# A change to a kernel

A Trainium2 kernel in raw Bass for eight cores. Each change is traced through the code before it is run; then its result is given, and at the end why.

## The inputs

From the reference program:

~~~python
kernel_name = 'mk_xattn_seq_d2_seqx_r4_d8e294'
~~~

The reference program's inputs, by name, type and shape, before any split over the cores:

~~~text
x: float32 [8, 256, 512]
ctx_2048: float32 [8, 256, 512]
L0_xattn_Wq: float32 [32, 256]
L0_xattn_bq: float32 [32]
L0_xattn_Wk: float32 [32, 256]
L0_xattn_bk: float32 [32]
L0_xattn_Wv: float32 [256, 256]
L0_xattn_bv: float32 [256]
L1_xattn_ln1_w: float32 [512]
L1_xattn_ln1_b: float32 [512]
L1_xattn_ln2_w: float32 [512]
L1_xattn_ln2_b: float32 [512]
L1_xattn_maa_x: float32 [512]
L1_xattn_maa_w1: float32 [512, 160]
L1_xattn_maa_w2: float32 [5, 32, 512]
L1_xattn_maa_stack: float32 [1, 5, 512]
L1_xattn_time_decay: float32 [512]
L1_xattn_td_w1: float32 [512, 64]
L1_xattn_td_w2: float32 [64, 512]
L1_xattn_u: float32 [32, 16, 1]
L1_xattn_Wr: float32 [512, 512]
L1_xattn_Wk: float32 [512, 512]
L1_xattn_Wv: float32 [512, 512]
L1_xattn_Wg: float32 [512, 512]
L1_xattn_Wo: float32 [512, 512]
L1_xattn_gn_w: float32 [512]
L1_xattn_gn_b: float32 [512]
L1_xattn_ffn_maa_k: float32 [512]
L1_xattn_ffn_maa_r: float32 [512]
L1_xattn_Wfk: float32 [512, 512]
L1_xattn_Wfr: float32 [512, 512]
L1_xattn_Wfv: float32 [512, 512]
~~~

## The kernel

This version passes the check below. Parts that the changes do not touch are left out, as marked.

~~~python
from contextlib import ExitStack
import concourse.bass as bass
from concourse import mybir
ALU = mybir.AluOpType
ACT = mybir.ActivationFunctionType
AX_X, AX_XY = mybir.AxisListType.X, mybir.AxisListType.XY
F32 = mybir.dt.float32
NCORES = 8
P = 128
TOK, E = 256, 512
NH = 2
T = TOK // NH
NT = E // P
DQ = 32
H, D = 32, 16
SL = E // P
G = D // SL
DM, DD = 32, 64
NMIX = 5
MIX_K, MIX_W, MIX_V, MIX_R, MIX_G = range(NMIX)
ROW = TOK + 1
# ... lines 22 to 28 stand in the diff
CROWS = GP * SL
NCH = SL * G // GP
NS = 6
# ... lines 32 to 34 left out
VECS = ["ln1_w", "ln1_b", "maa_x", "time_decay", "u", "gn_w", "gn_b", "ln2_w", "ln2_b", "ffn_k", "ffn_r"]
# ... lines 36 to 39 left out
CONST_W = MAA0 + NMIX * SL
# ... lines 41 to 49 stand in the diff
FILLS = {"load": 12, "shift": 4, "h": 2}
_INS = ["wqk", "bqk", "ctx", "x", "wv", "consts", "heads", "state", "maa_w1", "maa_w2", "td_w1", "td_w2",
        "Wv", "Wk", "Wr", "Wg", "Wo", "Wfk", "Wfr", "Wfv"]
def xattn_rwkv_kernel(nc, io, out_dram):
    with ExitStack() as ctx:
        def sb(name, *shape):
            return ctx.enter_context(nc.sbuf_tensor(name, list(shape), F32))
        def sem(name):
            return ctx.enter_context(nc.semaphore(name))
        states = sb("states", P, NS, CROWS, T)
# ... lines 60 to 63 left out
        wv = sb("wv", P, NH, TOK)
        consts = sb("consts", P, CONST_W)
        heads = sb("heads", P, HEADS_W)
# ... lines 67 to 74 stand in the diff
        ident = consts[:, IDENT0:IDENT0 + P]
        bv = consts[:, BV0:BV0 + NH]
        vecs = {n: consts[:, VEC0 + i * SL:VEC0 + (i + 1) * SL] for i, n in enumerate(VECS)}
        maa_stack = consts[:, MAA0:MAA0 + NMIX * SL].rearrange("p (f s) -> p f s", s=SL)
# ... lines 79 to 87 left out
        vT = sb("vT", P, NT, TOK)
        exp_T = sb("exp_T", P, NT, E)
        exp_sum = sb("exp_sum", P, E)
        neg_max, row_sum, sum_inv = sb("neg_max", P, NT), sb("row_sum", P, NT), sb("sum_inv", P, NT)
        inv_diag = sb("inv_diag", P, NT, P)
        x_res = sb("x_res", P, NH, E)
        xn = sb("xn", P, NH, E)
# ... lines 95 to 102 stand in the diff
        k_sb, v_sb, gate = (sb(n, P, SL, TOK) for n in ["k_sb", "v_sb", "gate"])
        w_tok1, k_mod = (x[:, :, :].rearrange("p a (c t) -> p (a c) t", t=TOK) for x in (x_in, ctx_in))
# ... lines 105 to 116 stand in the diff
        xn2 = xn
        xc, sx2 = xa, sx
# ... lines 119 to 124 left out
        bank = [ctx.enter_context(nc.psum_tensor(f"bank{i}", [P, 512], F32)) for i in range(8)]
        reduce_bank, head_bank, wo_bank, xcT_bank, fill_bank = bank[3], bank[4], bank[7], bank[6], bank[7]
        decay_bank = (bank[5], bank[1])
        var_of, rstd_of = xcT_bank[:, 0:T], xcT_bank[:, T:2 * T]
# ... lines 129 to 134 left out
        def slots(ps):
            return ps[:, :].rearrange("p (s t) -> p s t", t=T)
        def toks(h):
            return slice(h * T, (h + 1) * T)
# ... lines 139 to 144 left out
        w_qk, ctx_landed, w_bqk, w_v0, w_const, w_heads, w_state, w_mix = (sem(n) for n in [
# ... lines 146 to 148 left out
        spread_ready = sem("spread_ready")
        vrep_landed = [sem(f"vrep{gp}_landed") for gp in range(G // GP)]
        out_stored = sem("out_stored")
        consts_set = sem("consts_set")
# ... lines 153 to 156 left out
        attnT_ready = [sem(f"attnT{n}_ready") for n in range(NT)]
# ... lines 158 to 167 stand in the diff
        tw_ready, rate_ready, decay_ready, first_decay_ready = sem("tw_ready"), sem("rate_ready"), sem("decay_ready"), sem("first_decay_ready")
        w_ready, pair_decay_ready, pair_decay0_ready = sem("w_ready"), sem("pair_decay_ready"), sem("pair_decay0_ready")
        k_ready, v_ready, k_second_ready = sem("k_ready"), sem("v_ready"), sem("k_second_ready")
        k_first0_ready, k_first_ready = sem("k_first0_ready"), sem("k_first_ready")
        gate_ready, gate_w_ready = sem("gate_ready"), sem("gate_w_ready")
        pool_kv_ready, added, pool_added = sem("pool_kv_ready"), sem("added"), sem("pool_added")
        kv_ready, row0_ready, scanned, prod_ready, reduced = (sem(n) for n in [
            "kv_ready", "row0_ready", "scanned", "prod_ready", "reduced"])
        bonus_ready, bonus_filled, bonus_v_ready = sem("bonus_ready"), sem("bonus_filled"), sem("bonus_v_ready")
        uk_ready = sem("uk_ready")
# ... lines 178 to 184 stand in the diff
        shift_diff_ready, shift_filled, sx2_first_ready = sem("shift_diff_ready"), sem("shift_filled"), sem("sx2_first_ready")
# ... lines 186 to 188 left out
        fk1_filled = sem("fk1_filled")
# ... lines 190 to 196 stand in the diff
        KEYS_READY = (2, 3)
        def drained(h, use):
# ... lines 199 to 204 left out
            if use == "m2":
                return (xm_ready[MIX_V], 1) if h > 0 else (slot_mixed, SL)
            if use == "td2" and h == 0:
# ... lines 208 to 215 stand in the diff
            return bank[FRONT_BANKS[h, use]]
        def filled(h, use):
            return AT[h, use] + 1
# ... lines 219 to 225 stand in the diff
            s, gp = divmod(c, G // GP)
            v_rows = vrep[:, gp * GP:(gp + 1) * GP, :, toks(h)].rearrange("p g s t -> p (g s) t")
            k_row = k_mod[:, s, toks(h)].unsqueeze(1).to_broadcast([P, CROWS, T])
            return products_of(h, c)[:, :, :], v_rows, k_row
# ... lines 230 to 234 left out
        def _(sp):
            def load(dst, src, s):
                sp.dma_start(dst, src).then_inc(s, 16)
# ... lines 238 to 243 left out
            load(consts[:], io["consts"], w_const)
            load(w_proj["Wv"][:], io["Wv"], w_landed["Wv"])
# ... lines 246 to 252 stand in the diff
                load(w_proj[n][:], io[n], w_landed[n])
            load(heads[:], io["heads"], w_heads)
# ... lines 255 to 260 left out
            for g in range(G):
                for to in range(G):
                    sp.dma_start(vrep[H * to:H * (to + 1), g, :, toks(1)], v_sb[H * g:H * (g + 1), :, toks(1)]).then_inc(vrep_landed[g // GP], 16)
            for h in range(NH):
                for c, cols in enumerate(FV_COLS):
                    sp.wait_ge(out_ready, h * len(FV_COLS) + c + 1)
# ... lines 267 to 273 stand in the diff
            def fill(n, idle=fill_bank):
# ... lines 275 to 321 left out
            def claim(h, use):
                ps = FRONT_BANKS[h, use]
                before = [u for u in FRONT[:AT[h, use]] if FRONT_BANKS[u] == ps]
                if before:
                    pe.wait_ge(*drained(*before[-1]))
                return bank[ps]
# ... lines 328 to 333 left out
            def front_w1_first():
                pe.wait_ge(w_mix, W_MIX)
                ps = claim(0, "w1")
                for s in range(SL):
# ... lines 338 to 369 stand in the diff
                        if early:
                            last.then_inc(slot_filled, 1)
                        if s == SL - 1:
                            last.then_inc(front_filled, 1)
            def first_values():
                for s in range(SL):
                    pe.wait_ge(values_centred, s + 1)
                    pe.wait_ge(xv_ready, s + 1)
                    for o in range(SL):
# ... lines 379 to 383 left out
                        if s == SL - 1:
                            last.then_inc(front_filled, 1)
            def project(h, use, name, f, outs=range(SL), last_part=True):
# ... lines 387 to 395 stand in the diff
                pe.wait_ge(v_ready, SL)
                ps = claim(0, f"spread{g}")
                for to in range(G):
                    last = mm(ps[H * to:H * (to + 1), :], ident[:, H * g:H * (g + 1)], v_sb[:, :, toks(0)], start=True, stop=True)
                last.then_inc(front_filled, 1)
# ... lines 401 to 414 stand in the diff
                pe.wait_ge(v_ready, SL + 1)
# ... lines 416 to 445 left out
            def back_residual(h):
                if h > 0:
                    pe.wait_ge(xr2_ready, h * SL)
                pe.wait_ge(gate_ready, 1)
                pe.wait_ge(x_mid_ready, h + 1)
# ... lines 451 to 457 stand in the diff
                    pe.wait_ge(normed, SL + s + 1 if h > 0 else SL)
                    last = mm(wo_bank[:, :], yw[:, s, toks(h)], w_tok["Wo"][:, s, :], start=False, stop=(s == SL - 1))
# ... lines 460 to 524 left out
            mix(0, MIX_V, MIX_W, MIX_K, MIX_R)
# ... lines 526 to 542 stand in the diff
            mix(1, MIX_W, MIX_R)
            project(1, "k", "Wk", MIX_K)
# ... lines 545 to 556 stand in the diff
            project(1, "g", "Wg", MIX_G, range(0, 1), last_part=False)
# ... lines 558 to 582 left out
        def _(dve):
# ... lines 584 to 634 left out
            def front_ln(h):
# ... lines 636 to 638 left out
                v.bn_aggr(ln_mv[:, h, :], ln_stat[:, h, :]).then_inc(mv_ready, 1)
                if h == 0:
                    return
# ... lines 642 to 650 stand in the diff
                dve.wait_ge(w_const, 16)
                dve.wait_ge(xa_prev_ready, 1)
                for s in range(SL):
                    now = xa[:, s, h * T + 1:(h + 1) * T + 1]
                    dve.wait_ge(xa_ready, s + 1)
                    v.tensor_tensor(sx[:, s, toks(h)], xa[:, s, h * T:(h + 1) * T], now, ALU.subtract).then_inc(sx_ready, 1)
                    dve.wait_ge(sx_ready, s + 1)
# ... lines 658 to 673 stand in the diff
                    if s in VALUE_SLOT_BANK:
# ... lines 675 to 682 left out
            def first_decay():
                dve.wait_ge(w_ready, 1)
                v.tensor_tensor(pair_decay[:, 0, 0, 1:T1], firsts(w_tok1[:, 0:1, toks(0)])[:, 0, :], seconds(w_tok1[:, 0:1, toks(0)])[:, 0, :], ALU.mult).then_inc(pair_decay0_ready, 1)
                dve.wait_ge(xm_ready[MIX_R], 1)
                dve.wait_ge(pair_decay0_ready, 1)
                v.tensor_copy(decay_rows(0), pair_decay[:, 0, 0, :].unsqueeze(1).to_broadcast([P, SROWS, T1])).then_inc(first_decay_ready, 1)
# ... lines 689 to 706 left out
            def wkv_receptance(h):
# ... lines 708 to 711 left out
                v.tensor_tensor(seconds(ps), seconds(ps), firsts(w_tok1[:, :, toks(h)]), ALU.mult).then_inc(r_mod_ready, 1)
            def wkv_bonus_v(h):
                dve.wait_ge(bonus_filled, h + 1)
                if h > 0:
                    dve.wait_ge(reduced, SL)
                c_row = head_bank[:, 0:T].unsqueeze(1).to_broadcast([P, SL, T])
# ... lines 718 to 731 stand in the diff
                dve.wait_ge(row0_ready, 1 + h * (c // 2 + 1))
                if h * NCH + c < DVE_KV:
# ... lines 734 to 744 left out
            def wkv_prod(h, c, n=1):
# ... lines 746 to 748 left out
                r_row = slots(front_bank(h, "r"))[:, s, :].rearrange("p (m e) -> p m e", e=2).unsqueeze(1).to_broadcast([P, n * CROWS, HT, 2])
                freed = h * NCH + c + n - 1 - NS
                if freed >= 0:
                    dve.wait_ge(reduced, freed // (G // GP) + 1)
                st = pairs[:, c:c + n, :, 0:HT].rearrange("p b r m -> p (b r) m").unsqueeze(3).to_broadcast([P, n * CROWS, HT, 2])
# ... lines 754 to 776 stand in the diff
                        scale.then_inc(normed, 1)
                        continue
# ... lines 779 to 784 stand in the diff
# ... lines 785 to 810 left out
            def back_out(h):
                dve.wait_ge(th_ffn_ready, h + 1)
                for c, cols in enumerate(FV_COLS):
# ... lines 814 to 817 left out
                    v.scalar_tensor_tensor(x_res[:, h, cols], th_ffn[:, h, cols], 0.5, x_res[:, h, cols], ALU.mult, ALU.add).then_inc(out_ready, 1)
            v.memset(ones[:, :], 1.0).then_inc(consts_set, 1)
# ... lines 820 to 825 stand in the diff
# ... lines 826 to 831 left out
# ... lines 832 to 846 stand in the diff
            mix(1, MIX_K)
# ... lines 848 to 860 stand in the diff
            decay_of_pairs(1)
# ... lines 862 to 875 stand in the diff
# ... lines 876 to 894 left out
        def _(act):
# ... lines 896 to 918 left out
            def first_std():
                act.wait_ge(mv_ready, 1)
                a(ln_var[:, 0:1], ln_mv[:, 0, 1:2], ACT.Sqrt, bias=eps_col[:, 0:1]).then_inc(first_std_ready, 1)
            def front_xa(h):
                act.wait_ge(front_filled, filled(h, "xnT"))
# ... lines 924 to 941 stand in the diff
                    act.wait_ge(w_ready, 2)
                a(rate[:, s, :], slots(front_bank(h, "td2"))[:, s, :], ACT.Exp, bias=vecs["time_decay"][:, s:s + 1]).then_inc(rate_ready, 1)
# ... lines 944 to 946 left out
            def td_decay(h, s):
                n = h * SL + s
                act.wait_ge(pair_decay_ready, h + 1)
                if n == 1:
                    act.wait_ge(k_second_ready, KEYS_READY[0])
# ... lines 952 to 966 stand in the diff
                    act.wait_ge(front_filled, filled(0, f"v{o}"))
                    a(v_sb[:, o, toks(0)], front_bank(0, f"v{o}")[:, 0:T], ACT.Copy).then_inc(v_ready, 1)
# ... lines 969 to 973 left out
            def front_gate(h):
                act.wait_ge(front_filled, filled(h, "g"))
                a(gate[:, :, toks(h)], slots(front_bank(h, "g")), ACT.Silu).then_inc(gate_ready, 1)
            def gate_affine(h):
                act.wait_ge(gate_ready, h + 1)
# ... lines 979 to 985 stand in the diff
                act.wait_ge(stat2_ready, h + 1)
                a(x_res[:, h, :], wo_bank[:, :], ACT.Copy).then_inc(x1_ready, 1)
            def back_square(h):
                act.wait_ge(reduced, (h + 1) * SL)
                for q in range(0, SL, PAIR):
# ... lines 991 to 996 stand in the diff
# ... lines 997 to 1022 left out
            def back_kk(h):
# ... lines 1024 to 1029 left out
                for o in range(SL):
                    act.wait_ge(fk1_filled, o + 1)
                    a(kk[h][:, o, :], fk_bank[o][:, 0:T], ACT.Relu).then_inc(relu_ready, 1)
                    act.wait_ge(relu_ready, 1 + o + 1)
                    a(kk[h][:, o, :], kk[h][:, o, :], ACT.Square).then_inc(kk_ready, 1)
            def back_th(h):
                act.wait_ge(fr_filled, h + 1)
                act.wait_ge(weighted, NH)
                a(th_ffn[:, h, :], fr_bank[h][:, :], ACT.Tanh, scale=0.5).then_inc(th_ffn_ready, 1)
            attention_inputs()
            attention_exp(0)
            attention_exp(1)
# ... lines 1042 to 1049 left out
            bring_sqrt()
# ... lines 1051 to 1056 stand in the diff
            td_rate(0, 0)
            td_token(0, slice(0, 1))
            keys(0, "k0", slice(0, 1))
            spread(1)
# ... lines 1061 to 1072 stand in the diff
            td_decay(0, 2)
# ... lines 1074 to 1079 left out
                td_rate(1, s)
# ... lines 1081 to 1091 stand in the diff
            back_x1(0)
# ... lines 1093 to 1106 left out
        def _(pool):
            g_ = nc.gpsimd
# ... lines 1109 to 1118 left out
            def row0(c):
                pool.wait_ge(prod_ready, c + 2)
                g_.tensor_copy(pairs[:, c:c + 2, :, 0], pairs[:, c:c + 2, :, HT]).then_inc(row0_ready, 1)
# ... lines 1122 to 1126 left out
            def products(h, c):
                s, gp = divmod(c, G // GP)
                if h == 0 and s == 0:
                    pool.wait_ge(k_first0_ready, 1)
                    pool.wait_ge(k_second_ready, 1)
                else:
                    pool.wait_ge(k_first_ready, h + 1)
                    pool.wait_ge(k_second_ready, KEYS_READY[h])
                if h == 0:
# ... lines 1136 to 1142 stand in the diff
            def add(h, c):
                pool.wait_ge(pool_kv_ready, h * NCH + c + 1 - DVE_KV)
                if h > 0:
                    pool.wait_ge(row0_ready, 1 + c // 2 + 1)
                g_.tensor_tensor(*add_operands(h, c), ALU.add).then_inc(pool_added, 1)
# ... lines 1148 to 1150 left out
            def first_token():
# ... lines 1152 to 1157 left out
                for i, x in enumerate([xk2, xr2]):
                    g_.tensor_tensor(x[:, :, 0], ffn_first[:, 1 + i, :], xc[:, :, 1], ALU.add).then_inc(first_added, 1)
            def receptance_add():
# ... lines 1161 to 1171 stand in the diff
                g_.tensor_scalar(exp_n[:, n, :], exp_n[:, n, :], sum_inv[:, n:n + 1], 1.0, ALU.mult, ALU.mult).then_inc(attn_ready, 1)
# ... lines 1173 to 1177 left out
            pool.wait_ge(v0_filled, NT)
# ... lines 1179 to 1201 stand in the diff
def kernel(**inputs):
    import numpy as np
# ... lines 1204 to 1206 left out
    def t(name):
        return np.asarray(inputs[name])
    def channels(w, axis):
        shape = w.shape
        w = w.reshape(shape[:axis] + (H, G, SL) + shape[axis + 1:]).swapaxes(axis, axis + 1)
        return w.reshape(shape[:axis] + (P, SL) + shape[axis + 1:])
# ... lines 1213 to 1216 left out
    pre0, pre1 = "L0_xattn_", "L1_xattn_"
# ... lines 1218 to 1221 left out
    arrays = {
        "wqk": np.concatenate([by_partition(t(pre0 + "Wq").T), by_partition(t(pre0 + "Wk").T)], axis=2),
        "bqk": np.concatenate([np.stack([t(pre0 + "bq"), t(pre0 + "bk")], axis=1)] * (P // DQ), axis=0),
        "wv": by_partition(t(pre0 + "Wv").T),
# ... lines 1226 to 1232 stand in the diff
    for n in ["Wo", "Wfr", "Wfv"]:
        arrays[n] = channels(t(pre1 + n).T, 0)
# ... lines 1235 to 1239 left out
    for core in range(NCORES):
        c = context[core]
        states = c[2:2 + D].reshape(H, G, SL * D).swapaxes(0, 1).reshape(P, SL * D)
# ... lines 1243 to 1245 left out
    io = {n: nc.dram_tensor(f"in_{n}", given[0][f"in_{n}"].shape, _mybir.dt.from_np(given[0][f"in_{n}"].dtype), kind="ExternalInput").ap() for n in _INS}
# ... lines 1247 to 1250 left out
~~~

## The check

Each version is built for the chip and then run in the instruction-level simulator with its race detector on. The run must end, and the outputs must be finite and agree with the reference within bounds. A version can fail by a data race, a semaphore race, a deadlock, NaN or inf, wrong values, a read of memory that it has not written, or a refusal by the build. The simulator fills memory that was never written with NaN and refuses most reads of bytes that still belong to an earlier tile.

## Change 1, to the kernel above

~~~diff
--- before.py
+++ after.py
@@ -22,7 +22,7 @@
 HROW = T + 1
 HT = T // 2
 T1 = HT + 1
-DVE_KV = 2
+DVE_KV = 1
 SROWS = 4
 PAIR = 2
 GP = 2
@@ -41,9 +41,9 @@
 HEADS_W = H + 2 * P
 STATE_W = SL * D + 2 * SL
 FRONT_BANKS = {(0, "xnT"): 0, (0, "w1"): 1, (0, "m2"): 2, (0, "m1"): 6, (0, "m0"): 0, (0, "m3"): 5, (0, "v0"): 1, (0, "v1"): 3, (0, "v2"): 4, (0, "v3"): 7,
-               (0, "td1"): 2, (0, "spread0"): 1, (0, "td2"): 2, (0, "k0"): 6, (0, "spread1"): 3, (0, "td2s"): 2, (1, "xnT"): 0, (0, "spread2"): 4, (0, "spread3"): 6,
-               (0, "k"): 1, (0, "w1b"): 6, (1, "w1"): 0, (0, "m4"): 6, (1, "m2"): 2, (1, "m0"): 0, (0, "r"): 7, (1, "v"): 4,
-               (1, "m1"): 2, (1, "m3"): 0, (1, "k"): 3, (1, "td1"): 2, (1, "td2"): 0, (0, "g"): 6, (1, "r"): 2, (1, "m4"): 0, (1, "g"): 0, (0, "fk"): 0}
+               (0, "td1"): 2, (0, "spread0"): 1, (0, "td2"): 2, (0, "k0"): 6, (0, "spread1"): 3, (0, "td2s"): 2, (0, "m4"): 7, (1, "xnT"): 0, (0, "spread2"): 4,
+               (0, "spread3"): 6, (0, "k"): 1, (1, "w1"): 0, (1, "m2"): 2, (1, "m0"): 0, (0, "r"): 7, (1, "v"): 4,
+               (1, "m1"): 2, (1, "m3"): 0, (1, "k"): 3, (1, "td1"): 2, (1, "td2"): 0, (1, "m4"): 6, (0, "g"): 0, (1, "r"): 2, (1, "g"): 0, (0, "fk"): 0}
 FRONT = list(FRONT_BANKS)
 VALUE_SLOT_BANK = {0: 4, 1: 7}
 AT = {use: i for i, use in enumerate(FRONT)}
@@ -67,8 +67,8 @@
         state_in = sb("state_in", P, STATE_W)
         maa_w1 = sb("maa_w1", P, SL, NMIX * DM)
         maa_w2a = sb("maa_w2a", P, SL, P)
-        low_rank = sb("low_rank", DD + DM, SL, P)
-        td_w2, maa_w2b = low_rank[0:DD], low_rank[DD:DD + DM]
+        low_rank = sb("low_rank", DD + DM + 1, SL, P)
+        td_w2, maa_w2b = low_rank[0:DD], low_rank[DD:DD + DM + 1]
         td_w1 = sb("td_w1", P, SL, DD)
         w_proj = {n: sb(n, P, SL, SL, P) for n in ["Wr", "Wk", "Wv", "Wg", "Wfk"]}
         w_tok = {n: sb(n, P, SL, E) for n in ["Wo", "Wfr", "Wfv"]}
@@ -95,8 +95,8 @@
         ln_stat, ln_mv, ln_var, ln_rstd = sb("ln_stat", P, NH, 6), sb("ln_mv", P, NH, 2), sb("ln_var", P, NH), sb("ln_rstd", P, NH)
         xa, sx = sb("xa", P, SL, ROW), sb("sx", P, SL, TOK)
         h_a = sb("h_a", P, TOK)
-        low_act = sb("low_act", DD + DM, TOK)
-        tw, h_b = low_act[0:DD], low_act[DD:DD + DM]
+        low_act = sb("low_act", DD + DM + 1, TOK)
+        tw, h_b = low_act[0:DD], low_act[DD:DD + DM + 1]
         xm = [sb(f"xm{f}", P, SL, T) for f in range(NMIX)]
         xx = xm[MIX_G]
         rate = inv_diag
@@ -105,12 +105,12 @@
         pair_decay = sb("pair_decay", P, NH, SL, T1)
         bonus, bonus_v2 = exp_T[:, 0:2, :].rearrange("p a n -> p (a n)")[:, 0:SL * (T + HT)].rearrange("p (s t) -> p s t", t=T + HT), exp_sum[:, 0:SL * HT].rearrange("p (s t) -> p s t", t=HT)
         xx1 = exp_sum[:, :].rearrange("p (s t) -> p s t", t=T)
-        products_now = sb("products_now", P, CROWS, T)
+        products_now = [sb("products_now", P, CROWS, T)[:, :, :], vT[:, :, :].rearrange("p m (a t) -> p (m a) t", t=T)]
         vrep = sb("vrep", P, G, SL, TOK)
         exp_n = vrep[:, 0:2, :, :].rearrange("p g s t -> p (g s t)").rearrange("p (n m) -> p n m", m=E)
         gate_b = gate
         bonus_v = exp_T[:, 2:4, :].rearrange("p a (c t) -> p (a c) t", t=TOK)
-        sq, rstd = vT, wv[:, 0, :]
+        sq, rstd = xn[:, :, :].rearrange("p a (c t) -> p (a c) t", t=TOK), wv[:, 0, :]
         gate_w, yw = th_ffn[:, :, :].rearrange("p a (c t) -> p (a c) t", t=TOK), bonus_v
         ln2_stat, ln2_mv, ln2_var, ln2_rstd = sb("ln2_stat", P, NH, 6), sb("ln2_mv", P, NH, 2), sb("ln2_var", P, NH), sb("ln2_rstd", P, NH)
         ln2_neg_mean, ln2_shift = sb("ln2_neg_mean", P, 1), sb("ln2_shift", P, 1)
@@ -158,10 +158,10 @@
         attn_filled, x_mid_ready = sem("attn_filled"), sem("x_mid_ready")
         front_filled = sem("front_filled")
         stat_ready, mv_ready, lvar_ready, lrstd_ready, xn_ready = (sem(n) for n in ["stat_ready", "mv_ready", "lvar_ready", "lrstd_ready", "xn_ready"])
-        first_std_ready = sem("first_std_ready")
+        first_std_ready, neg_mean_ready, mean_scaled = sem("first_std_ready"), sem("neg_mean_ready"), sem("mean_scaled")
         xa_prev_ready = sem("xa_prev_ready")
-        xa_ready, sx_ready, sx1_ready, sx1_scaled, xx1_ready = (sem(n) for n in ["xa_ready", "sx_ready", "sx1_ready", "sx1_scaled", "xx1_ready"])
-        xx_ready, ha_ready, hb_ready = sem("xx_ready"), sem("ha_ready"), [sem(f"hb{h}_ready") for h in range(NH)]
+        xa_ready, sx_ready, sx1_ready, xx1_ready = (sem(n) for n in ["xa_ready", "sx_ready", "sx1_ready", "xx1_ready"])
+        xx_ready, ha_ready = sem("xx_ready"), sem("ha_ready")
         mixed = [sem(f"mixed{f}") for f in range(NMIX)]
         xm_ready = [sem(f"xm{f}_ready") for f in range(NMIX)]
         slot_filled, slot_mixed, xv_ready = sem("slot_filled"), sem("slot_mixed"), sem("xv_ready")
@@ -178,7 +178,7 @@
         bonus_cross_ready, r_mod_ready = sem("bonus_cross_ready"), sem("r_mod_ready")
         sq_ready, var_filled, gstd_ready, grstd_ready = (sem(n) for n in ["sq_ready", "var_filled", "gstd_ready", "grstd_ready"])
         weighted, normed, gated, wo_filled, x1_ready = (sem(n) for n in ["weighted", "normed", "gated", "wo_filled", "x1_ready"])
-        gate_b_ready, slot_scaled = sem("gate_b_ready"), sem("slot_scaled")
+        gate_b_ready, slot_scaled, affine_ready = sem("gate_b_ready"), sem("slot_scaled"), sem("affine_ready")
         value_summed, value_mean_ready, values_centred, state_summed = sem("value_summed"), sem("value_mean_ready"), sem("values_centred"), sem("state_summed")
         xr2_scaled = sem("xr2_scaled")
         scaled, ffn_vecs_ready, first_scaled, first_added = sem("scaled"), sem("ffn_vecs_ready"), sem("first_scaled"), sem("first_added")
@@ -190,7 +190,7 @@
         xcT_filled, xc_ready, sx2_ready, xk2_ready, xr2_ready = (sem(n) for n in ["xcT_filled", "xc_ready", "sx2_ready", "xk2_ready", "xr2_ready"])
         relu_ready, kk_ready, fr_filled, th_ffn_ready, fv_filled, gated_ffn, out_ready = (sem(n) for n in [
             "relu_ready", "kk_ready", "fr_filled", "th_ffn_ready", "fv_filled", "gated_ffn", "out_ready"])
-        DRAINED = {"xnT": (xa_ready, SL), "w1": (ha_ready, 1), "w1b": (hb_ready[0], 1), "k0": (k_second_ready, 1), "r": (prod_ready, NCH),
+        DRAINED = {"xnT": (xa_ready, SL), "w1": (ha_ready, 1), "k0": (k_second_ready, 1), "r": (prod_ready, NCH),
                    "td1": (tw_ready, 1), "td2": (rate_ready, SL), "g": (gate_ready, 1), "fk": (relu_ready, 1)}
         DRAINED.update({f"m{f}": (xm_ready[f], 1) for f in range(NMIX)})
         DRAINED.update({f"spread{g}": (spread_ready, g + 1) for g in range(G)})
@@ -208,8 +208,6 @@
                 return rate_ready, 1
             if use == "td2s":
                 return rate_ready, SL
-            if use == "w1" and h > 0:
-                return hb_ready[1], 1
             s, per = DRAINED[use]
             return s, (h + 1) * per
         def front_bank(h, use):
@@ -219,7 +217,8 @@
         def buf(h, c):
             return (h * NCH + c) % NS
         def products_of(h, c):
-            return states[:, c, :, :] if h * NCH + c < DVE_KV else products_now
+            n = h * NCH + c
+            return states[:, c, :, :] if n < DVE_KV else products_now[n % 2]
         def decay_rows(n):
             return decay_bank[n % 2][:, 0:SROWS * T1].rearrange("p (a t) -> p a t", t=T1)
         def kv_operands(h, c):
@@ -246,7 +245,7 @@
             load(state_in[:], io["state"], w_state)
             load(maa_w1[:], io["maa_w1"], w_mix)
             load(maa_w2a[:], io["maa_w2"][0:P, :, :], w_mix)
-            load(maa_w2b, io["maa_w2"][P:P + DM, :, :], w_mix)
+            load(maa_w2b, io["maa_w2"][P:P + DM + 1, :, :], w_mix)
             load(td_w1[:], io["td_w1"], w_mix)
             load(td_w2, io["td_w2"], w_mix)
             for n in ["Wk", "Wr"]:
@@ -267,7 +266,7 @@
                     sp.dma_start(out_dram[toks(h), cols], x_res[:, h, cols]).then_inc(out_stored, 16)
             sp.wait_ge(out_stored, 16 * NH * len(FV_COLS))
         W_MIX = 16 * 5
-        CONSTS_SET = 4
+        CONSTS_SET = 5
         @block.tensor
         def _(pe):
             mm = nc.tensor.matmul
@@ -338,32 +337,19 @@
                     pe.wait_ge(xx_ready, s + 1)
                     last = mm(ps[:, 0:T], maa_w1[:, s, 0:P], xx[:, s, :], start=(s == 0), stop=(s == SL - 1))
                 last.then_inc(front_filled, 1)
-            def front_w1_gate():
-                ps = claim(0, "w1b")
-                for s in range(SL):
-                    last = mm(ps[DD:DD + DM, 0:T], maa_w1[:, s, P:NMIX * DM], xx[:, s, :], start=(s == 0), stop=(s == SL - 1))
-                last.then_inc(front_filled, 1)
             def front_w1(h):
-                pe.wait_ge(w_mix, W_MIX)
                 ps = claim(h, "w1")
-                pe.wait_ge(xx1_ready, 1)
-                for s in range(SL):
-                    mm(ps[:, 0:T], maa_w1[:, s, 0:P], xx1[:, s, :], start=(s == 0), stop=(s == SL - 1))
-                for s in range(SL):
-                    last = mm(ps[DD:DD + DM, T:2 * T], maa_w1[:, s, P:NMIX * DM], xx1[:, s, :], start=(s == 0), stop=(s == SL - 1))
+                for s in range(SL):
+                    pe.wait_ge(xx1_ready, s + 1)
+                    last = mm(ps[:, 0:T], maa_w1[:, s, 0:P], xx1[:, s, :], start=(s == 0), stop=(s == SL - 1))
                 last.then_inc(front_filled, 1)
             def mix(h, *group):
-                if MIX_G in group:
-                    pe.wait_ge(hb_ready[h], 1)
-                else:
-                    pe.wait_ge(ha_ready, h + 1)
-                if h > 0:
-                    pe.wait_ge(hb_ready[1], 1)
+                pe.wait_ge(ha_ready, h + 1)
                 ps = [slots(claim(h, f"m{f}")) for f in group]
                 for s in range(SL):
                     for f, of in zip(group, ps):
                         lo = f * DM % P
-                        w2, hid = (maa_w2a, h_a) if f * DM < P else (maa_w2b, h_b)
+                        w2, hid = maa_w2a, h_a
                         early = (h, f) == (0, MIX_V) and s in VALUE_SLOT_BANK
                         into = bank[VALUE_SLOT_BANK[s]][:, 0:T] if early else of[:, s, :]
                         last = mm(into, w2[lo:lo + DM, s, :], hid[lo:lo + DM, toks(h)], start=True, stop=True)
@@ -387,9 +373,10 @@
                 pe.wait_ge(w_landed[name], 16)
                 pe.wait_ge(xm_ready[f], h + 1 if f != MIX_V else 1)
                 ps = slots(claim(h, use))
+                x = xm[MIX_V] if (h, f) == (1, MIX_G) else xm[f]
                 for o in outs:
                     for s in range(SL):
-                        last = mm(ps[:, o, :], w_proj[name][:, s, o, :], xm[f][:, s, :], start=(s == 0), stop=(s == SL - 1))
+                        last = mm(ps[:, o, :], w_proj[name][:, s, o, :], x[:, s, :], start=(s == 0), stop=(s == SL - 1))
                 if last_part:
                     last.then_inc(front_filled, 1)
             def spread(g):
@@ -401,14 +388,25 @@
             def td_hidden(h):
                 pe.wait_ge(xm_ready[MIX_W], h + 1)
                 ps = claim(h, "td1")
-                for s in range(SL):
-                    last = mm(ps[0:DD, 0:T], td_w1[:, s, :], xm[MIX_W][:, s, :], start=(s == 0), stop=(s == SL - 1))
+                mixing_input = xx if h == 0 else xx1
+                for s in range(SL):
+                    mm(ps[0:DD, 0:T], td_w1[:, s, :], xm[MIX_W][:, s, :], start=(s == 0), stop=(s == SL - 1))
+                    last = mm(ps[DD:DD + DM, 0:T], maa_w1[:, s, P:NMIX * DM], mixing_input[:, s, :], start=(s == 0), stop=(s == SL - 1))
                 last.then_inc(front_filled, 1)
-            def td_out(h, use="td2", slots_of=range(SL)):
+            def first_decay():
+                pe.wait_ge(tw_ready, 1)
+                ps = slots(claim(0, "td2"))
+                mm(ps[:, 0, :], td_w2[:, 0, :], tw[:, toks(0)], start=True, stop=True).then_inc(front_filled, 1)
+            def decay_and_gate(h):
                 pe.wait_ge(tw_ready, h + 1)
-                ps = slots(claim(h, use))
-                for s in slots_of:
-                    last = mm(ps[:, s, :], td_w2[:, s, :], tw[:, toks(h)], start=True, stop=True)
+                use, slots_of = ("td2s", range(1, SL)) if h == 0 else ("td2", range(SL))
+                ps, of_gate = slots(claim(h, use)), slots(claim(h, "m4"))
+                for s in range(SL):
+                    if s in slots_of:
+                        decay = mm(ps[:, s, :], td_w2[:, s, :], tw[:, toks(h)], start=True, stop=True)
+                        if s == SL - 1:
+                            decay.then_inc(front_filled, 1)
+                    last = mm(of_gate[:, s, :], maa_w2b[:, s, :], h_b[:, toks(h)], start=True, stop=True)
                 last.then_inc(front_filled, 1)
             def wkv_bonus(h):
                 pe.wait_ge(w_heads, 16)
@@ -451,7 +449,7 @@
                 mm(wo_bank[:, :], ident, x_res[:, h, :], start=True, stop=False)
             def back_bias(h, slots_of, cols=slice(0, E)):
                 pe.wait_ge(w_landed["Wo"], 16)
-                pe.wait_ge(gate_b_ready, (h + 1) * SL)
+                pe.wait_ge(gate_b_ready, SL)
                 token_sum(wo_bank, gate_b[:, :, toks(h)], w_tok["Wo"], slots_of, False, False, cols)
             def back_wo(h):
                 for s in range(SL):
@@ -526,17 +524,15 @@
             first_values()
             td_hidden(0)
             spread(0)
-            td_out(0, "td2", range(0, 1))
+            first_decay()
             project(0, "k0", "Wk", MIX_K, range(0, 1))
             spread(1)
-            td_out(0, "td2s", range(1, SL))
+            decay_and_gate(0)
             front_xnT(1)
             spread(2)
             spread(3)
             project(0, "k", "Wk", MIX_K, range(1, SL))
-            front_w1_gate()
             front_w1(1)
-            mix(0, MIX_G)
             mix(1, MIX_V, MIX_K)
             project(0, "r", "Wr", MIX_R)
             project(1, "v", "Wv", MIX_V)
@@ -545,12 +541,11 @@
             wkv_bonus(0)
             td_hidden(1)
             wkv_reduce(0, 0)
-            td_out(1)
+            decay_and_gate(1)
             wkv_bonus_out(0)
             project(0, "g", "Wg", MIX_G)
             wkv_reduce(0, 1)
             project(1, "r", "Wr", MIX_R)
-            mix(1, MIX_G)
             wkv_reduce(0, 2)
             wkv_reduce(0, 3)
             back_residual(0)
@@ -642,9 +637,8 @@
                 dve.wait_ge(mv_ready, h + 1)
                 v.tensor_scalar(ln_var[:, h:h + 1], ln_mv[:, h, 1:2], EPS, None, ALU.add).then_inc(lvar_ready, 1)
             def front_ln_apply(h):
-                if h == 0:
-                    dve.wait_ge(first_std_ready, 1)
-                    v.reciprocal(ln_rstd[:, 0:1], ln_var[:, 0:1]).then_inc(lrstd_ready, 1)
+                dve.wait_ge(first_std_ready, 1)
+                v.reciprocal(ln_rstd[:, 0:1], ln_var[:, 0:1]).then_inc(lrstd_ready, 1)
                 dve.wait_ge(lrstd_ready, h + 1)
                 normalise(xn, h, ln_mv[:, h, 0:1], ln_rstd[:, h:h + 1], xn_ready)
             def front_tokens(h):
@@ -658,16 +652,28 @@
                     v.scalar_tensor_tensor(xx[:, s, :], sx[:, s, toks(h)], vecs["maa_x"][:, s:s + 1], now, ALU.mult, ALU.add).then_inc(xx_ready, 1)
             def mix(h, f):
                 if h > 0:
-                    dve.wait_ge(sx1_ready, 1)
+                    dve.wait_ge(sx1_ready, SL)
                 ps = slots(front_bank(h, f"m{f}"))
                 dve.wait_ge(front_filled, filled(h, f"m{f}"))
                 for s in range(SL):
                     v.scalar_tensor_tensor(ps[:, s, :], ps[:, s, :], maa_stack[:, f, s:s + 1], sx[:, s, toks(h)], ALU.add, ALU.mult).then_inc(mixed[f], 1)
                 done = h + 1 if f != MIX_V else 1
                 dve.wait_ge(mixed[f], done * SL)
-                if (h, f) == (1, MIX_G):
-                    dve.wait_ge(front_filled, filled(0, "g"))
                 v.tensor_tensor(xm[f][:, :, :], ps, xa[:, :, h * T + 1:(h + 1) * T + 1], ALU.add).then_inc(xm_ready[f], 1)
+            def mix_gate(h):
+                if h > 0:
+                    dve.wait_ge(sx1_ready, SL)
+                    dve.wait_ge(front_filled, filled(1, "v"))
+                ps = slots(front_bank(h, "m4"))
+                dve.wait_ge(front_filled, filled(h, "m4"))
+                v.tensor_tensor(ps, ps, sx[:, :, toks(h)], ALU.mult).then_inc(mixed[MIX_G], 1)
+                dve.wait_ge(mixed[MIX_G], h + 1)
+                to = xm[MIX_G] if h == 0 else xm[MIX_V]
+                v.tensor_tensor(to[:, :, :], ps, xa[:, :, h * T + 1:(h + 1) * T + 1], ALU.add).then_inc(xm_ready[MIX_G], 1)
+            def second_input():
+                for s in range(SL):
+                    dve.wait_ge(sx1_ready, s + 1)
+                    v.scalar_tensor_tensor(xx1[:, s, :], sx[:, s, toks(1)], vecs["maa_x"][:, s:s + 1], xa[:, s, T + 1:2 * T + 1], ALU.mult, ALU.add).then_inc(xx1_ready, 1)
             def mix_values():
                 x, ps = xm[MIX_V], slots(front_bank(0, "m2"))
                 for s in range(SL):
@@ -718,14 +724,16 @@
                 v.tensor_tensor(bonus_v[:, :, toks(h)], v_sb[:, :, toks(h)], c_row, ALU.mult).then_inc(bonus_v_ready, 1)
                 c_row = head_bank[:, T:T + HT].unsqueeze(1).to_broadcast([P, SL, HT])
                 v.tensor_tensor(bonus_v2[:, :, :], firsts(v_sb[:, :, toks(h)]), c_row, ALU.mult).then_inc(bonus_v_ready, 1)
-            def wkv_kv(h, c):
-                s, gp = divmod(c, G // GP)
+            def first_products():
                 dve.wait_ge(k_second_ready, 1)
                 dve.wait_ge(k_first0_ready, 1)
-                dve.wait_ge(spread_ready, GP * (gp + 1))
-                v.tensor_tensor(*kv_operands(h, c), ALU.mult).then_inc(kv_ready, 1)
+                k_row = k_mod[:, 0, toks(0)].unsqueeze(1).to_broadcast([P, SL, T])
+                dve.wait_ge(spread_ready, 1)
+                v.tensor_tensor(states[:, 0, 0:SL, :], vrep[:, 0, :, toks(0)], k_row, ALU.mult).then_inc(kv_ready, 1)
+                dve.wait_ge(front_filled, filled(0, "spread1"))
+                v.tensor_tensor(states[:, 0, SL:2 * SL, :], slots(front_bank(0, "spread1")), k_row, ALU.mult).then_inc(kv_ready, 1)
             def wkv_add(h, c):
-                dve.wait_ge(kv_ready, c + 1)
+                dve.wait_ge(kv_ready, GP)
                 v.tensor_tensor(*add_operands(h, c), ALU.add).then_inc(added, 1)
             def wkv_scan(h, c):
                 n = h * SL + c // (G // GP)
@@ -754,23 +762,22 @@
                 out = states[:, buf(h, c):buf(h, c) + n, :, :].rearrange("p b r (m e) -> p (b r) m e", e=2)
                 v.tensor_tensor(out, st, r_row, ALU.mult).then_inc(prod_ready, n)
             def back_weight(h):
-                dve.wait_ge(gate_w_ready, (h + 1) * SL)
+                dve.wait_ge(gate_w_ready, SL)
                 dve.wait_ge(reduced, (h + 1) * SL)
                 dve.wait_ge(sq_ready, (h + 1) * SL)
                 v.tensor_tensor(yw[:, :, toks(h)], slots(reduce_bank), gate_w[:, :, toks(h)], ALU.mult).then_inc(weighted, 1)
             def back_scale(h):
                 dve.wait_ge(gstd_ready, h + 1)
+                if h == 0:
+                    v.reciprocal(rstd[:, toks(0)], rstd[:, toks(0)]).then_inc(grstd_ready, 1)
+                    dve.wait_ge(grstd_ready, 1)
+                    r_row = rstd[:, toks(0)].unsqueeze(1).to_broadcast([P, SL, T])
+                    v.tensor_tensor(yw[:, :, toks(0)], slots(reduce_bank), r_row, ALU.mult).then_inc(scaled, 1)
+                    return
                 v.reciprocal(rstd_of, rstd[:, toks(h)]).then_inc(grstd_ready, 1)
                 dve.wait_ge(grstd_ready, h + 1)
-                dve.wait_ge(weighted, h + 1)
-                if h == 0:
-                    r_row = rstd_of.unsqueeze(1).to_broadcast([P, SL, T])
-                    v.tensor_tensor(slots(reduce_bank), yw[:, :, toks(h)], r_row, ALU.mult).then_inc(scaled, 1)
-                    dve.wait_ge(scaled, 1)
-                    dve.wait_ge(gate_b_ready, SL)
-                    v.tensor_tensor(yw[:, :, toks(h)], slots(reduce_bank), gate_b[:, :, toks(h)], ALU.add).then_inc(normed, SL)
-                    return
-                dve.wait_ge(gate_b_ready, NH * SL)
+                dve.wait_ge(weighted, 1)
+                dve.wait_ge(gate_b_ready, SL)
                 for s in range(SL):
                     scale = v.tensor_tensor(yw[:, s, toks(h)], yw[:, s, toks(h)], rstd_of, ALU.mult)
                     if s == 0:
@@ -779,6 +786,10 @@
                     scale.then_inc(slot_scaled, 1)
                     dve.wait_ge(slot_scaled, s)
                     v.tensor_tensor(yw[:, s, toks(h)], yw[:, s, toks(h)], gate_b[:, s, toks(h)], ALU.add).then_inc(normed, 1)
+            def back_gate():
+                dve.wait_ge(gate_ready, 1)
+                dve.wait_ge(affine_ready, SL)
+                v.tensor_tensor(yw[:, :, toks(0)], slots(reduce_bank), gate[:, :, toks(0)], ALU.mult).then_inc(normed, SL)
             def back_ln(h):
                 dve.wait_ge(wo_filled, h + 1)
                 v.bn_stats(ln2_stat[:, h, :], wo_bank[:, :]).then_inc(stat2_ready, 1)
@@ -820,6 +831,7 @@
             v.memset(eps_col[:, :], EPS).then_inc(consts_set, 1)
             v.memset(half_neg[:, :], -0.5).then_inc(consts_set, 1)
             v.memset(pair_decay[:, :, :, 0:1], 0.0).then_inc(consts_set, 1)
+            v.memset(low_act[DD + DM:DD + DM + 1, :], 1.0).then_inc(consts_set, 1)
             dve.wait_ge(consts_set, CONSTS_SET)
             key_weights()
             attention()
@@ -832,15 +844,14 @@
             mix_values()
             mix(0, MIX_W)
             mix(0, MIX_K)
-            front_ln_apply(1)
             mix(0, MIX_R)
             first_decay()
             first_key()
-            wkv_kv(0, 0)
+            first_products()
             wkv_add(0, 0)
             wkv_scan(0, 0)
-            wkv_kv(0, 1)
-            wkv_add(0, 1)
+            second_input()
+            mix_gate(0)
             decay_of_pairs(0)
             wkv_scan(0, 1)
             mix(1, MIX_V)
@@ -848,13 +859,13 @@
             wkv_bonus(0)
             wkv_receptance(0)
             wkv_scan(0, 2)
-            mix(0, MIX_G)
             wkv_scan(0, 3)
             mix(1, MIX_W)
             wkv_prod(0, 0, 2)
             mix(1, MIX_R)
             wkv_bonus_v(0)
             wkv_prod(0, 2, 2)
+            mix_gate(1)
             wkv_scan(0, 4)
             wkv_scan(0, 5)
             wkv_prod(0, 4, 2)
@@ -862,14 +873,13 @@
             wkv_scan(0, 6)
             wkv_scan(0, 7)
             wkv_prod(0, 6, 2)
-            mix(1, MIX_G)
             wkv_bonus(1)
             wkv_receptance(1)
             wkv_scan(1, 0)
             wkv_scan(1, 1)
-            back_weight(0)
             back_scale(0)
             wkv_prod(1, 0, 2)
+            back_gate()
             wkv_scan(1, 2)
             back_ln(0)
             wkv_scan(1, 3)
@@ -924,18 +934,22 @@
                 ps = slots(front_bank(h, "xnT"))
                 for s in range(SL):
                     a(xa[:, s, h * T + 1:(h + 1) * T + 1], ps[:, s, :], ACT.Identity, bias=vecs["ln1_b"][:, s:s + 1], scale=vecs["ln1_w"][:, s:s + 1]).then_inc(xa_ready, 1)
+            def front_apply():
+                act.wait_ge(mv_ready, NH)
+                a(ln2_neg_mean[:, :], ln_mv[:, 1, 0:1], ACT.Copy, scale=-1.0).then_inc(neg_mean_ready, 1)
+                act.wait_ge(neg_mean_ready, 1)
+                act.wait_ge(lrstd_ready, NH)
+                a(ln2_shift[:, :], ln2_neg_mean[:, :], ACT.Copy, scale=ln_rstd[:, 1:2]).then_inc(mean_scaled, 1)
+                act.wait_ge(mean_scaled, 1)
+                a(xn[:, 1, :].rearrange("p (s g h) -> p h g s", s=SL, g=G), x_res[:, 1, :].rearrange("p (h g s) -> p h g s", s=SL, g=G),
+                  ACT.Identity, bias=ln2_shift[:, 0:1], scale=ln_rstd[:, 1:2]).then_inc(xn_ready, 1)
             def front_h(h):
                 act.wait_ge(front_filled, filled(h, "w1"))
                 ps = front_bank(h, "w1")
                 a(h_a[:, toks(h)], ps[:, 0:T], ACT.Tanh).then_inc(ha_ready, 1)
-                if h > 0:
-                    a(h_b[:, toks(h)], ps[DD:DD + DM, T:2 * T], ACT.Tanh).then_inc(hb_ready[1], 1)
-            def front_h_gate():
-                act.wait_ge(front_filled, filled(0, "w1b"))
-                a(h_b[:, toks(0)], front_bank(0, "w1b")[DD:DD + DM, 0:T], ACT.Tanh).then_inc(hb_ready[0], 1)
             def td_hidden(h):
                 act.wait_ge(front_filled, filled(h, "td1"))
-                a(tw[:, toks(h)], front_bank(h, "td1")[0:DD, 0:T], ACT.Tanh).then_inc(tw_ready, 1)
+                a(low_act[0:DD + DM, toks(h)], front_bank(h, "td1")[0:DD + DM, 0:T], ACT.Tanh).then_inc(tw_ready, 1)
             def td_rate(h, s):
                 act.wait_ge(front_filled, filled(h, "td2s" if h == 0 and s > 0 else "td2"))
                 if h > 0:
@@ -952,15 +966,13 @@
                 if n >= 2:
                     act.wait_ge(scanned, (n - 1) * (G // GP) * GP)
                 a(decay_rows(n), pair_decay[:, h, s, :].unsqueeze(1).to_broadcast([P, SROWS, T1]), ACT.Copy).then_inc(decay_ready, 1)
-            def shift_scale():
-                act.wait_ge(sx1_ready, 1)
-                for s in range(SL):
-                    a(xx1[:, s, :], sx[:, s, toks(1)], ACT.Copy, scale=vecs["maa_x"][:, s:s + 1]).then_inc(sx1_scaled, 1)
             def evacuate(h, use, dst, ready):
                 act.wait_ge(front_filled, filled(h, use))
                 a(dst[:, :, toks(h)], slots(front_bank(h, use)), ACT.Copy).then_inc(ready, 1)
             def spread(g):
                 act.wait_ge(front_filled, filled(0, f"spread{g}"))
+                if g == 1:
+                    act.wait_ge(kv_ready, GP)
                 a(vrep[:, g, :, toks(0)], slots(front_bank(0, f"spread{g}")), ACT.Copy).then_inc(spread_ready, 1)
             def first_values():
                 for o in range(SL):
@@ -979,7 +991,7 @@
                 act.wait_ge(front_filled, filled(1, "w1"))
                 for s in range(SL):
                     a(gate_w[:, s, toks(h)], gate[:, s, toks(h)], ACT.Copy, scale=vecs["gn_w"][:, s:s + 1]).then_inc(gate_w_ready, 1)
-                act.wait_ge(gate_w_ready, (h + 1) * SL)
+                act.wait_ge(gate_w_ready, SL)
                 for s in range(SL):
                     a(gate_b[:, s, toks(h)], gate[:, s, toks(h)], ACT.Copy, scale=vecs["gn_b"][:, s:s + 1]).then_inc(gate_b_ready, 1)
             def back_x1(h):
@@ -991,6 +1003,10 @@
                     a(sq[:, q:q + PAIR, toks(h)], slots(reduce_bank)[:, q:q + PAIR, :], ACT.Square).then_inc(sq_ready, PAIR)
             def bring_sqrt():
                 a(wait_col[:, :], eps_col[:, :], ACT.Sqrt)
+            def back_affine():
+                act.wait_ge(scaled, 1)
+                for s in range(SL):
+                    a(slots(reduce_bank)[:, s, :], yw[:, s, toks(0)], ACT.Identity, bias=vecs["gn_b"][:, s:s + 1], scale=vecs["gn_w"][:, s:s + 1]).then_inc(affine_ready, 1)
             def back_gstd(h):
                 act.wait_ge(var_filled, h + 1)
                 a(rstd[:, toks(h)], var_of, ACT.Sqrt, bias=eps_col[:, 0:1]).then_inc(gstd_ready, 1)
@@ -1051,6 +1067,7 @@
             first_std()
             front_xa(0)
             front_h(0)
+            front_apply()
             first_values()
             td_hidden(0)
             spread(0)
@@ -1061,12 +1078,10 @@
             front_xa(1)
             spread(2)
             spread(3)
-            shift_scale()
             for s in range(1, SL):
                 td_rate(0, s)
             td_token(0, slice(1, SL))
             keys(0, "k", slice(1, SL))
-            front_h_gate()
             front_h(1)
             td_decay(0, 1)
             bonus_keys(0, slice(0, SL))
@@ -1081,11 +1096,11 @@
             td_token(1, slice(0, SL))
             td_decay(1, 0)
             front_gate(0)
-            gate_affine(0)
             td_decay(1, 1)
             bring_sqrt()
             back_square(0)
             back_gstd(0)
+            back_affine()
             td_decay(1, 2)
             front_gate(1)
             gate_affine(1)
@@ -1136,7 +1151,7 @@
                     pool.wait_ge(spread_ready, GP * (gp + 1))
                 else:
                     pool.wait_ge(vrep_landed[gp], 16 * GP * G)
-                earlier = h * NCH + c - DVE_KV
+                earlier = h * NCH + c - DVE_KV - 1
                 if earlier > 0:
                     pool.wait_ge(pool_added, earlier)
                 g_.tensor_tensor(*kv_operands(h, c), ALU.mult).then_inc(pool_kv_ready, 1)
@@ -1161,11 +1176,9 @@
                 pool.wait_ge(xr2_scaled, SL)
                 g_.tensor_tensor(xr2[:, :, 1:T], xr2[:, :, 1:T], xc[:, :, 2:T + 1], ALU.add).then_inc(xr2_ready, SL)
             def front_shift():
-                pool.wait_ge(xa_ready, NH * SL)
-                g_.tensor_tensor(sx[:, :, toks(1)], xa[:, :, T:2 * T], xa[:, :, T + 1:2 * T + 1], ALU.subtract).then_inc(sx1_ready, 1)
-            def front_input():
-                pool.wait_ge(sx1_scaled, SL)
-                g_.tensor_tensor(xx1[:, :, :], xx1[:, :, :], xa[:, :, T + 1:2 * T + 1], ALU.add).then_inc(xx1_ready, 1)
+                for s in range(SL):
+                    pool.wait_ge(xa_ready, SL + s + 1)
+                    g_.tensor_tensor(sx[:, s, toks(1)], xa[:, s, T:2 * T], xa[:, s, T + 1:2 * T + 1], ALU.subtract).then_inc(sx1_ready, 1)
             pool.wait_ge(consts_set, CONSTS_SET)
             for n in range(NT):
                 pool.wait_ge(sum_inv_ready, n + 1)
@@ -1179,23 +1192,28 @@
             g_.tensor_tensor(shift_diff[:, 1:T], ident[:, 0:T - 1], ident[:, 1:T], ALU.subtract).then_inc(shift_diff_ready, 1)
             ffn_scales()
             front_shift()
-            front_input()
+            products(0, 1)
             keys(0)
-            for c in range(2, NCH):
+            products(0, 2)
+            add(0, 1)
+            for c in range(3, NCH):
                 products(0, c)
-                add(0, c)
+                add(0, c - 1)
             keys(1)
-            for c in range(0, 6):
+            products(1, 0)
+            add(0, NCH - 1)
+            row0(0)
+            for c in range(1, 6):
                 products(1, c)
-                if c % 2 == 0:
-                    row0(c)
-                add(1, c)
+                add(1, c - 1)
+                if c % 2 == 1:
+                    row0(c + 1)
+            add(1, 5)
             ln_power(0, ln2_var, ln2_rstd, lvar2_ready, lrstd2_ready)
             products(1, 6)
-            row0(6)
+            products(1, 7)
             add(1, 6)
             first_token()
-            products(1, 7)
             add(1, 7)
             receptance_add()
             ln_power(1, ln2_var, ln2_rstd, lvar2_ready, lrstd2_ready)
@@ -1226,7 +1244,7 @@
         "consts": np.concatenate([np.eye(P, dtype=np.float32), by_partition(t(pre0 + "bv").reshape(TOK, 1))[:, :, 0]] + [column[n] for n in VECS] + [stack], axis=1),
         "heads": np.concatenate([same_head[:, 0:H], same_head, same_head * np.float32(1.0 / D)], axis=1),
         "maa_w1": channels(t(pre1 + "maa_w1"), 0),
-        "maa_w2": channels(t(pre1 + "maa_w2").reshape(NMIX * DM, E), 1).transpose(0, 2, 1),
+        "maa_w2": channels(np.concatenate([t(pre1 + "maa_w2").reshape(NMIX * DM, E), t(pre1 + "maa_stack").reshape(NMIX, E)[MIX_G:]], axis=0), 1).transpose(0, 2, 1),
         "td_w1": channels(t(pre1 + "td_w1"), 0),
         "td_w2": channels(t(pre1 + "td_w2"), 1).transpose(0, 2, 1),
     }
~~~

### Trace

1. Hunks in order.
- DVE_KV becomes 1. FRONT_BANKS drops "w1b", moves (0,"m4") to bank 7, (1,"m4") to bank 6 and (0,"g") to bank 0.
- low_rank and low_act grow to 97 partitions. maa_w2b and h_b become rows 64:97.
- products_now becomes two buffers, the second being vT. sq moves to xn.
- Semaphores: neg_mean_ready, mean_scaled and affine_ready are added. sx1_scaled and hb_ready go.
- PE: front_w1_gate goes. td_hidden now also computes the gate's hidden rows. first_decay and decay_and_gate replace td_out and mix(·,MIX_G).
- DVE: mix_gate, second_input, first_products and back_gate are added. back_weight(0) goes. back_scale(0) is rewritten.
- ACT: front_apply and back_affine are added. shift_scale, front_h_gate and gate_affine(0) go.
- Pool: front_shift works per slot, and products and adds are staggered. Host: maa_w2 gains a row.

2. Are the 97-row operands sound? DD=64 and DM=32. `maa_w2` has 5*32+1=161 rows, so the load 128:161 gives 33 rows for low_rank[64:97]. The constant row is `v.memset(low_act[DD + DM:DD + DM + 1, :], 1.0)`, at partition 96. It is covered by CONSTS_SET=5, which matches one added increment. The Tanh writes rows 0:96 and leaves row 96 alone. PE sees row 96 through tw_ready, since ACT needs the normalised data that DVE produced after the memset. SBUF reserves all 128 partitions, so space does not grow.

3. Do the two accumulation groups in td_hidden clash? They write partitions 0:64 and 64:96 of one bank. The Trainium skill's PSUM page makes the zero region bank × written quadrants, so quadrants 0-1 and quadrant 2 are independent. Closed.

4. Bank claims. decay_and_gate(0) claims bank 2 after (0,"td2"), rate_ready 1, and bank 7 after v3, v_ready. It fills td2s and then m4, the FRONT order. (0,"r") in bank 7 now waits for xm_ready[MIX_G] 1, and DVE runs mix_gate(0) before mix(1,MIX_V), so no cycle. For h=1, td2 takes bank 0 after (1,"m3") and m4 takes bank 6 after spread3. (0,"g") takes bank 0 after (1,"td2"), rate_ready 8, which ACT gives before front_gate(0). Order holds.

5. Pool buffers. products(0,1) is n=1 and uses vT: 4*2=8 rows of 128, equal to CROWS. n=2 uses buffer 0 with earlier=0. n=3 waits pool_added 1, given by add(0,1) just before. Middle, n=8: earlier=6, and adds 1 to 6 have run. Last, n=15: earlier=13, and adds up to n=13 give 13. add(0,1) waits pool_kv_ready 1. row0(0), (2), (4), (6) precede add(1,0), (1,2), (1,4), (1,6). row0(6) waits prod_ready 8, which DVE reaches before scan(1,0). No cycle.

6. Start-up chain: ACT spread(1) waits kv_ready 2, from first_products. That needs spread_ready 1 and spread1 filled, both earlier. front_xa(1) then releases front_shift, second_input and front_w1(1). DVE's second_input follows first_products, so this chain moves.

7. Where is xx1 read now? `xx1 = exp_sum[:, :]` is read by front_w1(1) and, newly, by td_hidden(1): `mixing_input = xx if h == 0 else xx1`. The same bytes carry `bonus_v2`, exp_sum[:, 0:SL*HT], 4*64=256 columns, i.e. slots 0 and 1 of xx1. The writer is DVE's wkv_bonus_v(0): `v.tensor_tensor(bonus_v2[:, :, :], ...)`.

8. Is the write ordered after the read? PE runs mix(1, W, R), project(1,"k"), wkv_bonus(0), td_hidden(1). wkv_bonus_v(0) waits only `bonus_filled, h + 1`, a count that by name and threshold belongs to PE's wkv_bonus(0), issued before td_hidden(1); the incrementing line is left out. For front_w1(1) that covered the read. For td_hidden(1) it does not.

9. Could an earlier DVE wait cover it? mix(1,MIX_R) waits filled(1,"m3"), below filled(1,"td1") in FRONT. wkv_prod(0,0,2) has freed=-5, so no reduced wait. mix_gate(1), which waits past td1, comes after wkv_bonus_v(0). scan(0,3) uses slot 1 decays, which ACT makes before its td_hidden(1). td_hidden(1) itself waits xm_ready[MIX_W] 2, which DVE gives before the write, so PE's read and DVE's write both follow that point with nothing between them. This is an unordered read and write of exp_sum.

10. For h=0, xx is xm[MIX_G]. mix_gate(0) overwrites it after filled(0,"m4"), past td1. For h=1, mix_gate writes xm[MIX_V] after filled(1,"v"). Both are covered.

11. Removed back_weight(0): who counts `weighted`? Only the call for h=1 is left to increment it in the printed lines, total 1, and back_scale(1) was lowered to `dve.wait_ge(weighted, 1)`. ACT's back_th still has `act.wait_ge(weighted, NH)`, NH=2, in unchanged text. Unless an unseen line increments it, back_th never starts, th_ffn_ready stays 0, back_out waits and no output is stored. That is a second fault, near the end of the program.

12. back_scale(0): gstd_ready 1 follows var, sq and reduced 4, so reduce_bank is complete. back_affine waits scaled 1 and back_gate waits affine_ready 4. In sequence. sq in xn against xn2 rests on lines left out.

13. Weighing: two faults stand. The exp_sum conflict is unordered on every schedule and lies in the middle of the run, before the first output projection. The unmet `weighted` wait is equally firm, but it is reached only in the final feed-forward stage. With the detector on, the exp_sum race should be reported first. If it is not, the run stops in back_th.

Verdict before the run: it fails with a data race (chance of passing: 3 in 100).

### Result

The version failed with a data race.

~~~text
RaceCondition: Single-core race (core 0)
WRITE(exp_sum) without proper synchronization with prior op READ(exp_sum) which is PE instruction #242, but this WRITE is only synchronized with PE instructions through #240.
Prior Instruction I-445 :  PE Matmult out=[dt.float32@bank2_set+32768:[[512, 32], [1, 128]]] in=[dt.float32@exp_sum_set:[[512, 128], [1, 128]], dt.float32@maa_w1_set+128:[[640, 128], [1, 32]]] start_tensor_calc=True stop_tensor_calc=False tile_size=(128, 32) tile_position=(0, 64) 
Current Instruction I-954 : DVE TensorTensor out=[dt.float32@exp_sum_set:[[512, 128], [1, 256]]] in=[dt.float32@v_sb_set:[[1024, 128], [256, 4], [2, 64]], dt.float32@bank4_set+128:[[512, 128], [0, 4], [1, 64]]] op=AluOpType.mult  update:S[bonus_v_ready]++1
~~~

## Trying a fix

Steps 7 to 9 found it: PE #242, I-445, is `td_hidden(1)` reading `exp_sum`; the DVE write I-954 is `wkv_bonus_v(0)`, ordered only through #240. It needs a wait for (1, "td1"). Step 11's short `weighted` count, likely one increment against `NH`, needs lowering as well.

~~~diff
--- before.py
+++ after.py
@@ -719,4 +719,5 @@
             def wkv_bonus_v(h):
                 dve.wait_ge(bonus_filled, h + 1)
+                dve.wait_ge(front_filled, filled(1, "td1"))
                 if h > 0:
                     dve.wait_ge(reduced, SL)
@@ -1051,5 +1052,5 @@
             def back_th(h):
                 act.wait_ge(fr_filled, h + 1)
-                act.wait_ge(weighted, NH)
+                act.wait_ge(weighted, 1)
                 a(th_ffn[:, h, :], fr_bank[h][:, :], ACT.Tanh, scale=0.5).then_inc(th_ffn_ready, 1)
             attention_inputs()
~~~

The new wait counts the last matmul of `td_hidden(1)`, so both groups have read `xx1`. That matmul needs `mix(1, MIX_W)` and `mix(1, MIX_K)`, which DVE issues earlier, so no cycle is visible. `back_th` now waits for the one remaining increment, from `back_weight(1)`, which still orders the reads of `gate_w` before `th_ffn` is written. The risk left is a hidden race over `sq` in `xn` or over `reduce_bank`, whose waits stand in left-out lines. Chance of passing: 75 in 100.

The patched version passed the check.

The run passed with both hunks, so the race is gone; nothing was run on a chip. The patch cures the fault. It also holds the `bonus_v` write, which needs no such wait; the wait could stand just before the `bonus_v2` write. The `weighted` hunk was not tested alone, and its count rests partly on left-out lines. "both groups have read `xx1`" is false: the `td_w1` group reads `xm[MIX_W]`.

## Why change 1 failed

The rule that decides the case comes from the code and the message: a wait on PE's count covers PE's instructions only up to the one whose increment meets it, with whatever is ordered before that one. Before the change `front_w1(1)`, issued ahead of `wkv_bonus(0)`, was the only printed PE reader of `xx1`, so `bonus_filled` covered it.

The new wait is met by the last matmul of `td_hidden(1)`, and by the Trainium skill's TensorE page matmuls complete in program order. The engines run independently by the skill's overview, so on a chip DVE could overwrite `xx1` under the matmuls and spoil the gate's hidden values. It was not run on a chip.

The trace in hindsight. The forecast of a data race was right, and steps 7 to 9, which decided it, hold. Step 8 inferred the source of `bonus_filled` from its name, and the message agrees. Step 9's place for ACT's `td_hidden(1)`, step 11's count of `weighted` increments, and step 12's `sq` against `xn2` rest partly on left-out lines.

The likely second fault, `act.wait_ge(weighted, NH)`, was never seen in a run: the race stopped the first one, and the patched version had the wait lowered to 1. Its pass shows that one increment is enough to end the run, but not that the count of 2 would have hung it.

To carry over. When a matmul is moved later on PE and reads a buffer that shares bytes with another name, recheck each later writer of those bytes: some wait at or before it on its engine must be met by an increment ordered at or after the new last reader, directly or through another engine. When one of two producer calls is removed, recount every wait on its semaphore, in unchanged lines too.
